# A change to a kernel

A Trainium2 kernel in raw Bass. Each change is traced through the code before it is run; then its result is given, and at the end why.

## The inputs

From the reference program:

~~~python
kernel_name = 'mk_gnn_preln_d1_gnn_r64_127d04'
~~~

The reference program's inputs, by name, type and shape:

~~~text
x: float32 [100000, 128]
src: int32 [25000]
dst: int32 [25000]
edge_weight: float32 [25000]
L0_gnn_W1: float32 [128, 256]
L0_gnn_b1: float32 [256]
L0_gnn_Wrel2: float32 [256, 256]
L0_gnn_brel2: float32 [256]
L0_gnn_Wroot2: float32 [256, 256]
L0_gnn_Wrel3: float32 [256, 128]
L0_gnn_brel3: float32 [128]
L0_gnn_Wroot3: float32 [256, 128]
L0_gnn_g0: float32 [128]
L0_gnn_be0: float32 [128]
L0_gnn_g1: float32 [256]
L0_gnn_be1: float32 [256]
L0_gnn_g2: float32 [256]
L0_gnn_be2: float32 [256]
L0_gnn_g3: float32 [128]
L0_gnn_be3: float32 [128]
~~~

## The kernel

This version passes the check below. Parts that the changes do not touch are left out, as marked.

~~~python
from contextlib import ExitStack
import concourse.bass as bass
from concourse import mybir
FP = mybir.dt.float32
FR = mybir.dt.float32r
BF = mybir.dt.bfloat16
I32 = mybir.dt.int32
ALU = mybir.AluOpType
ACT = mybir.ActivationFunctionType
AXIS = mybir.AxisListType
P = 128
C = 128
TC = C + 2
G = 8
W = P * G
EG = 4
CW = P * EG
CH = W // CW
NS = 4
ES = 2
PS = 125
# ... lines 22 to 24 left out
TILES, CHUNKS = -(-NODES // W), -(-EDGES // CW)
MASK = -3.0e38
class Phase:
# ... lines 28 to 31 left out
    def sb(self, name, shape, dt=FP):
        return self.memory.enter_context(self.nc.sbuf_tensor(f"{self.name}_{name}", shape, dt))
    def pb(self, name, banks):
        return self.memory.enter_context(self.nc.psum_tensor(f"{self.name}_{name}", [128, banks, 512], FP))
# ... lines 36 to 39 left out
    def slots(self, name, n):
        return [self.sem(f"{name}{j}") for j in range(n)]
# ... lines 42 to 57 left out
def wait_use(eng, sem, i, per=1, upto=None, base=0):
    if isinstance(i, int) and i < 0:
        return
    eng.wait_ge(sem, i * per + (base + (per if upto is None else upto)))
def pipeline(eng, rounds, streams):
# ... lines 63 to 66 left out
    extra = max(-(-lag // slots) for slots, stages in streams for lag, _ in stages)
    def round_(i):
        for turn in range(most):
            for slots, stages in streams:
# ... lines 71 to 73 left out
                for lag, step in stages:
# ... lines 75 to 87 left out
def side_by_side(ph, rounds, works):
    block = ph.start()
    def run(eng, name):
        parts = [w[name](eng) for w in works if name in w]
        if parts:
            pipeline(eng, rounds, [(slots, stages) for slots, stages, _ in parts])
# ... lines 94 to 102 left out
    @block.scalar
    def _(act):
        run(act, "scalar")
    @block.tensor
    def _(pe):
        run(pe, "tensor")
    @block.vector
    def _(dve):
        run(dve, "vector")
def before(i, j, d, slots):
    return i - (d - j + slots - 1) // slots if d > j else i, (j - d) % slots
def build(nc, x, src, dst, ew, prm, out):
    N, E = x.shape[0], src.shape[0]
    NT, EC = TILES, CHUNKS
    NP, EP = NT * W, EC * CW
    DI = -(-NT // NS)
    ET, TS = EP // P, E // PS
    TB = -(-ET // 128)
    TR = ET // TB
    FULL = N // W * W
    PL = (N - FULL) // G
    LAST = E - (ET - 1) * P
    EI = DI
    assert (N, E) == (NODES, EDGES) and E == PS * TS and ET == TB * TR and FULL + PL * G == N and NT * ES == EC * NS
    H1 = prm["W1"].shape[1]
    BN = NT * CH + EC
    def dram(name, shape, dt=FP):
        return nc.dram_tensor(name, shape, dt, kind="Internal").ap()
    h0 = dram("h0_rows", (N + EP, TC))
    h1 = dram("h1_dense", (NT, C, 2, W))
    h2 = dram("h2_dense", (NT, C, 2, W))
    h3 = dram("h3_dense", (NT, C, 1, W))
# ... lines 135 to 141 stand in the diff
    r_rs = dram("row_rsqrt_deg_dst", (E,))
    r_neg_edge = dram("row_neg_edge", (EP,), BF)
    r_out = dram("row_out_node", (E,), I32)
    def tile_of(rows, k, tail=N):
        if isinstance(k, int) and k == NT - 1 and tail < NP:
            return rows[FULL:tail, :].rearrange("(p g) c -> p g c", g=G)
        return rows[0:NP if tail == NP else FULL, :].rearrange("(t p g) c -> t p g c", p=P, g=G)[k]
    def held(k):
        return PL if isinstance(k, int) and k == NT - 1 else P
    keep = ExitStack()
    with keep:
        def sb(name, shape, dt=FP):
            return keep.enter_context(nc.sbuf_tensor(name, shape, dt))
        ident = sb("ident", [128, 128])
        ones_row = sb("ones_row", [1, 128], BF)
        zero_row = sb("zero_row", [P, 2 * TC])
        w1 = sb("w1", [C, 1, H1])
        wroot = [None, None, None, sb("wroot3", [C, 2, C])]
        wrel = [None, None, sb("wrel2", [C, 2, H1]), sb("wrel3", [C, 2, C])]
        wfold = [None, None, sb("wroot2_fold", [C, 2, H1]), sb("wroot3_fold", [C, 2, C])]
        wparts = [sb(f"wroot2_{n}", [C, 2, H1], FR) for n in ("top", "rest")]
        bias = [None] + [sb(f"bias{n}", [C, k]) for n, k in ((1, 2), (2, 2), (3, 1))]
        bfold = [None] + [sb(f"bias{n}_fold", [C, k]) for n, k in ((1, 2), (2, 2), (3, 1))]
        gam = [sb(f"gamma{n}", [C, k]) for n, k in enumerate((1, 2, 2, 1))]
        bet = [sb(f"beta{n}", [C, k]) for n, k in enumerate((1, 2, 2, 1))]
        sca = [sb(f"bn_scale{n}", [C, k]) for n, k in enumerate((1, 2, 2, 1))]
        sft = [sb(f"bn_shift{n}", [C, k]) for n, k in enumerate((1, 2, 2, 1))]
        stats = sb("bn_stats_all", [C, 2, BN, 6])
        pos_c = sb("pos_cols", [P, ET], I32)
        out_c = sb("out_cols", [P, ET], I32)
        dst_c = sb("dst_cols", [P, ET], I32)
        inv_c = sb("inv_deg_src_cols", [P, ET])
# ... lines 174 to 181 left out
        def front_sb(name, shape, dt=FP):
            return front.enter_context(nc.sbuf_tensor(name, shape, dt))
        wroot[2], wfold[1] = front_sb("wroot2", [C, 2, H1]), front_sb("w1_fold", [C, 1, H1])
        mval = front_sb("map_values", [P, ET, 2])
        src_c = front_sb("src_cols", [P, ET], I32)
        ew_c = front_sb("weight_cols", [P, ET])
        gathered = {key: [keep.enter_context(nc.semaphore(f"sw_{key}{j}")) for j in range(n)]
                    for key, n in (("map", 1), ("rows", ES), ("x", ES), ("out", 1))}
        stood = [0] * ES
        STEPS, CONSTANTS = 27, 11
        with Phase(nc, "setup") as ph:
# ... lines 193 to 198 left out
            pos_i, pos_t = ph.sb("pos_i", [PS, TS], I32), ph.sb("pos_t", [P, ET], I32)
# ... lines 200 to 213 left out
            def rows_of(eng, to, row, done):
                eng.dma_start(to[:, 0, :], row[0:TR * P].rearrange("(t p) -> t p", p=P)).then_inc(done, 16)
                eng.dma_start(to[0:TR - 1, 1, :], row[TR * P:(ET - 1) * P].rearrange("(t p) -> t p", p=P)).then_inc(done, 16)
                eng.dma_start(to[TR - 1:TR, 1, 0:LAST], row[(ET - 1) * P:E].rearrange("(t p) -> t p", t=1)).then_inc(done, 16)
# ... lines 218 to 265 left out
            def _(pool):
# ... lines 267 to 275 left out
                pool.iota(pos_t[:, :], pattern=[[P, ET]], base=0, channel_multiplier=1).then_inc(cst, 1)
# ... lines 277 to 299 left out
            def _(dve):
# ... lines 301 to 308 left out
                link(dve.tensor_tensor_scan(pa[:, :], same[:, :], zeros[:, :], 1.0, ALU.mult, ALU.add))
                link(dve.tensor_tensor_scan(sc[:, :], same[:, :], w_b[:, :], 0.0, ALU.mult, ALU.add))
# ... lines 311 to 315 left out
                link(dve.tensor_tensor_scan(crow[:, 1:PS + 1], arow[:, :], brow[:, :], 0.0, ALU.mult, ALU.add))
                dve.wait_ge(ps_, 3)
                link(dve.tensor_copy(carry[:, :], pst3[0:PS, 0, 0:1]))
                dve.tensor_tensor_scan(dif[:, :], same[:, :], w_b[:, :], carry[:, 0:1], ALU.mult, ALU.add).then_inc(fill, 1)
                dve.wait_ge(fill, 3)
                link(dve.tensor_scalar(deg[:, :], dif[:, :], 1.0, None, ALU.add))
                link(dve.tensor_scalar(root[:, :].bitcast(I32), deg[:, :].bitcast(I32), 1, None, ALU.logical_shift_right))
                link(dve.tensor_scalar(root[:, :].bitcast(I32), root[:, :].bitcast(I32), -1, RSQRT_SEED, ALU.mult, ALU.add))
                for _ in range(3):
                    link(dve.scalar_tensor_tensor(halves[:, :], root[:, :], -0.5, deg[:, :], ALU.mult, ALU.mult))
                    link(dve.tensor_tensor(halves[:, :], halves[:, :], root[:, :], ALU.mult))
                    link(dve.scalar_tensor_tensor(root[:, :], halves[:, :], 1.5, root[:, :], ALU.add, ALU.mult))
# ... lines 328 to 330 left out
                link(dve.tensor_scalar(pos_n[:, :], pos_i[:, :], float(N), None, ALU.add))
                link(dve.tensor_tensor(dif[:, :], d_b[:, :], pos_n[:, :], ALU.subtract))
                link(dve.tensor_tensor(dif[:, :], dif[:, :], last[:, :], ALU.mult))
                link(dve.tensor_tensor(sidx[:, :], dif[:, :], pos_n[:, :], ALU.add))
                link(dve.tensor_scalar(neg[:, :], last[:, :], -MASK, MASK, ALU.mult, ALU.add))
                assert done[0] == STEPS
                dve.tensor_copy(mval[:, :, 0], pos_t[:, :])
                dve.tensor_reduce(last_sum[:, :], last[:, :], AXIS.X, ALU.add).then_inc(counted, 1)
# ... lines 339 to 341 left out
                dve.tensor_scalar(neg_share[:, :], pst[0:128, 0, 0:1], float(NP - N), -1.0 / N, ALU.add, ALU.mult).then_inc(counted, 1)
# ... lines 343 to 347 left out
                link(dve.tensor_reduce(count[:, 0, :], above[:, :, :], AXIS.X, ALU.add))
                link(dve.tensor_scalar(count[:, 1, :], count[:, 0, :], float(DI - 2), None, ALU.min))
                link(dve.tensor_copy(rounds_first[:, :, :], count[:, :, :]))
                for n, t in enumerate((src_c[:, :], dst_c[:, :], ew_c[:, :], out_c[:, :], mval[:, :, 1])):
# ... lines 352 to 355 left out
                    dve.tensor_copy(t, pst4[0:P, n, 0:ET])
# ... lines 357 to 359 left out
        def norm_rows(ph, stored):
            got, mom, nrm, hn = (ph.slots(f"ln_{n}", NS) for n in ("rows", "moments", "scales", "normalised"))
            step, summed = ph.slots("ln_step", NS), ph.slots("ln_summed", NS)
            preset, kept = ph.sem("ln_preset"), ph.sem("ln_kept")
            xt, ho = ph.sb("ln_x", [P, NS, G, C]), ph.sb("ln_ho", [P, NS, G, TC])
            bs = ph.sb("ln_bs", [P, NS, G, 6])
            sm, df, q, ve, nm, rs, nb = (ph.sb(f"ln_{n}", [P, NS, G]) for n in ("sum", "dif", "q", "ve", "nmean", "rstd", "nbias"))
            ps = ph.pb("ln_ps", 1)
            def sync(sp):
                def load(i, j):
                    wait_use(sp, hn[j], i - 1)
                    k = i * NS + j
                    sp.dma_start(xt[0:held(k), j, :, :], tile_of(x, k)).then_inc(got[j], 16)
# ... lines 373 to 380 left out
            def vector(dve):
                dve.memset(ho[:, :, :, C:C + 1], float(EP)).then_inc(preset, 1)
                dve.memset(ho[:, :, :, C + 1:TC], 1.0).then_inc(preset, 1)
                def moments_of(i, j, between=None):
                    wait_use(dve, got[j], i, 16)
                    for g in range(G):
                        ins = dve.bn_stats(bs[:, j, g, :], xt[:, j, g, :])
# ... lines 388 to 392 left out
                def pair_steps(a):
                    part = slice(a, a + 2)
                    bits = lambda t: t[:, part, :].bitcast(I32)
                    v, y, t = ve[:, part, :], rs[:, part, :], df[:, part, :]
                    todo = [
                        lambda: [dve.tensor_tensor(sm[:, part, :], bs[:, part, :, 1], bs[:, part, :, 4], ALU.add),
                                 dve.tensor_tensor(df[:, part, :], bs[:, part, :, 1], bs[:, part, :, 4], ALU.subtract),
                                 dve.tensor_tensor(q[:, part, :], bs[:, part, :, 2], bs[:, part, :, 5], ALU.add)],
                        lambda: [dve.tensor_scalar(nm[:, part, :], sm[:, part, :], -0.5, None, ALU.mult),
                                 dve.tensor_scalar(q[:, part, :], q[:, part, :], 1.0 / C, EPS, ALU.mult, ALU.add),
                                 dve.scalar_tensor_tensor(df[:, part, :], df[:, part, :], 0.25, df[:, part, :], ALU.mult, ALU.mult)],
                        lambda: [dve.tensor_tensor(ve[:, part, :], q[:, part, :], df[:, part, :], ALU.add)]]
                    todo += [lambda: [dve.tensor_scalar(bits(rs), bits(ve), 1, None, ALU.logical_shift_right)],
                             lambda: [dve.tensor_scalar(bits(rs), bits(rs), -1, RSQRT_SEED, ALU.mult, ALU.add)]]
                    todo += 3 * [lambda: [dve.scalar_tensor_tensor(t, y, -0.5, v, ALU.mult, ALU.mult)],
                                 lambda: [dve.tensor_tensor(t, t, y, ALU.mult)],
                                 lambda: [dve.scalar_tensor_tensor(y, t, 1.5, y, ALU.add, ALU.mult)]]
                    todo += [lambda: [dve.tensor_tensor(nb[:, part, :], nm[:, part, :], rs[:, part, :], ALU.mult)]]
# ... lines 411 to 439 left out
            def scalar(act):
                act.wait_ge(preset, 2)
                def normalise(i, j):
# ... lines 443 to 445 left out
                    for g in range(G):
                        ins = act.activation(ho[:, j, g, 0:C], xt[:, j, g, :], ACT.Relu, bias=nb[:, j, g:g + 1], scale=rs[:, j, g:g + 1])
                    ins.then_inc(hn[j], 1)
                return NS, [(2, normalise)], None
            def tensor(pe):
                def gram(i, j):
                    wait_use(pe, hn[j], i)
                    k = i * NS + j
                    rows = held(k)
                    first, final = isinstance(k, int) and k == 0, isinstance(k, int) and k == NT - 1
                    for g in range(G):
                        ins = pe.matmul(ps[:, 0, 0:TC], ho[0:rows, j, g, 0:C], ho[0:rows, j, g, :],
# ... lines 458 to 466 left out
        def map_scatter(ph, stored):
            gate, sem = ph.sem("ms_gate"), gathered["map"][0]
            def gpsimd(pool):
                def end():
                    for t in range(ET):
                        if t % (ES * EG) == 0:
                            gated(pool, stored, t // (ES * EG), 16)
                            pool.sem_inc(gate, 1)
                        rows = P if t < ET - 1 else LAST
                        pool.indirect_dma_start(h0[:, :], bass.IndirectOffsetOnAxis(ap=out_c[0:rows, t:t + 1], axis=0),
                                                mval[0:rows, t, :], None, element_offset=C).then_inc(sem, 16)
                    pool.wait_ge(sem, 16 * ET)
                return NS, [], end
            return dict(gpsimd=gpsimd)
        def dense_rows(ph, ps):
            got, flag, msk, tu, ev, mm, rl, st, sto = (ph.slots(f"dn_{n}", NS) for n in (
                "in", "flag", "masked", "turned", "column", "product", "relu", "stat", "stored"))
            gate = ph.sem("dn_gate")
# ... lines 485 to 487 left out
            def sync(sp):
                def load(i, j):
                    wait_use(sp, tu[j], i - 1, CH)
                    sp.dma_start(ht[:, j, :, :], tile_of(h0, i * NS + j, NP)).then_inc(got[j], 16)
# ... lines 492 to 498 left out
            def tensor(pe):
                def turn(i, j):
                    wait_use(pe, msk[j], i)
                    i1, j1 = before(i, j, 1, NS)
                    for c in range(CH):
                        wait_use(pe, ev[j1], i1, CH, c + 1)
                        for g in range(EG):
                            ins = pe.transpose(ps[:, c, g * P:(g + 1) * P], ht[:, j, c * EG + g, 0:C], ident[:, :])
# ... lines 507 to 540 left out
            def vector(dve):
                def mask(i, j):
                    wait_use(dve, got[j], i, 16)
# ... lines 544 to 546 left out
                def statistics(i, j):
                    for u in range(per):
                        m, c = divmod(u, CH)
                        wait_use(dve, rl[j], i, per, u + 1)
                        dve.sem_inc(gate, 1)
# ... lines 552 to 554 left out
        def edge_rows(ph, ps):
            names = "coefficients turned column spread message scan self z dst_product dst_relu dst_stat rows rows_out in_same in_mask used"
            co_s, tu, ev, spr, msg, scn, slf, zz, mm_d, rl_d, st_d, tr, ev_t, in_s, in_m, used = (ph.slots(f"ed_{x}", ES) for x in names.split())
            half, sto_d, sto_t, sto_h = (ph.slots(f"ed_{x}", ES) for x in ("half", "dst_stored", "rows_stored", "src_stored"))
            gate, gate_c, gate_d, gate_l, z0 = (ph.sem(f"ed_{x}") for x in ("gate", "gate_coefficients", "gate_stat", "gate_load", "zero_set"))
            gat = gathered["rows"]
            ts, td = ph.sb("ed_src_rows", [P, ES, EG, TC]), ph.sb("ed_dst_rows", [P, ES, EG, TC])
            co = ph.sb("ed_coef", [P, ES, 2, EG])
            xs, ms, se, xd = (ph.sb(f"ed_{n}", [C, ES, CW]) for n in ("src", "message", "sum", "dst"))
            ss, mk = ph.sb("ed_same", [C, ES, CW], BF), ph.sb("ed_mask", [1, ES, CW], BF)
            ho, tb = ph.sb("ed_ho", [C, ES, 2, CW]), ph.sb("ed_rows", [P, ES, EG, C])
            zero = ph.sb("ed_zero", [C, 1])
            tiles = tab[1][0:EP, :].rearrange("(k g p) c -> k p g c", p=P, g=EG)
            TURN, SPREAD, FIRST, SECOND = 4, 5, 6, 7
            HALVES = 2 * ES
            def chunk(step, part=None):
                def at(i, j):
                    if part is None:
                        step(i, j // 2, j % 2)
                    elif j % 2 == part:
                        step(i, j // 2)
                return at
            def gpsimd(pool):
                def end():
                    for k in range(EC):
# ... lines 580 to 582 left out
                        pool.sem_inc(gate, 1)
                        for to, idx in ((ts, src_c), (td, dst_c)):
                            for g in range(EG):
                                t = k * EG + g
                                pool.indirect_dma_start(to[:, j, g, :], None, h0[0:N, :],
                                                        bass.IndirectOffsetOnAxis(ap=idx[:, t:t + 1], axis=0)).then_inc(gat[j], 16)
                return ES, [], end
            def sync(sp):
                def load(i, j):
# ... lines 592 to 594 left out
                    sp.sem_inc(gate_l, 1)
# ... lines 596 to 601 left out
                def store_table(i, j):
                    k = i * ES + j
                    wait_use(sp, ev_t[j], i)
                    sp.dma_start(tiles[k], tb[:, j, :, :]).then_inc(sto_t[j], 16)
# ... lines 606 to 609 left out
                def end():
                    for j in range(ES):
                        for s in (sto_h, sto_t, sto_d):
                            sp.wait_ge(s[j], 16 * uses(ES, j))
                return HALVES, [(3, chunk(load, 0)), (5, chunk(store_src, 0)), (8, chunk(store_table, 0)), (8, chunk(store_dst, 1))], end
            def tensor(pe):
                def turn(i, j, part):
                    if part == 0:
                        wait_use(pe, gat[j], i, 16 * 2 * EG)
# ... lines 619 to 622 left out
                    for g in range(EG):
                        ins = pe.transpose(ps[:, TURN, g * P:(g + 1) * P], (ts, td)[part][:, j, g, 0:C], ident[:, :])
                    ins.then_inc(tu[j], 1)
                def spread(i, j, part):
                    if part == 0:
# ... lines 628 to 632 left out
                    for g in range(EG):
                        ins = pe.transpose(ps[:, SPREAD, g * P:(g + 1) * P], co[:, j, part, g:g + 1].broadcast_to([P, C]), ident[:, :])
                    ins.then_inc(spr[j], 1)
                def table(i, j):
# ... lines 637 to 639 left out
                    for g in range(EG):
# ... lines 641 to 655 left out
            def scalar(act):
                def columns(i, j, part):
                    wait_use(act, tu[j], i, 2, part + 1)
                    if part == 0:
# ... lines 660 to 663 left out
                    act.activation((xs, xd)[part][:, j, :], ps[:, TURN, 0:CW], ACT.Identity, bias=sft[0][:, 0:1],
                                   scale=sca[0][:, 0:1]).then_inc(ev[j], 1)
                def table_out(i, j):
                    wait_use(act, sto_t[j], i - 1, 16)
                    wait_use(act, tr[j], i)
                    act.activation(tb[:, j, :, :], ps[:, FIRST, 0:EG * C].rearrange("p (g c) -> p g c", g=EG), ACT.Copy).then_inc(ev_t[j], 1)
# ... lines 670 to 676 left out
            def vector(dve):
                dve.memset(zero[:, :], 0.0).then_inc(z0, 1)
                dve.wait_ge(z0, 1)
                def coefficients(i, j):
                    at = bass.ds((i * ES + j) * EG, EG)
                    wait_use(dve, gat[j], i, 16 * 2 * EG)
                    wait_use(dve, spr[j], i - 1, 2)
                    dve.sem_inc(gate_c, 1)
# ... lines 685 to 691 left out
                def sums(i, j):
# ... lines 693 to 703 left out
                    dve.tensor_tensor_scan(se[:, j, :], ss[:, j, :], ms[:, j, :], start, ALU.mult, ALU.add).then_inc(scn[j], 1)
                def self_loop(i, j):
# ... lines 706 to 710 left out
                    dve.tensor_tensor(xd[:, j, :], xd[:, j, :], se[:, j, :], ALU.add).then_inc(zz[j], 1)
                def statistics(i, j):
                    for m in range(2):
                        wait_use(dve, rl_d[j], i, 2, m + 1)
                        dve.sem_inc(gate_d, 1)
                        dve.bn_stats(stats[:, m, NT * CH + i * ES + j, :], ho[:, j, m, :]).then_inc(st_d[j], 1)
                return HALVES, [(2, chunk(coefficients, 0)), (5, chunk(sums, 0)), (5, chunk(self_loop, 1)), (8, chunk(statistics, 1))], None
            for j in range(ES):
                stood[j] += 16 * 2 * EG * uses(ES, j)
            return dict(sync=sync, gpsimd=gpsimd, tensor=tensor, vector=vector, scalar=scalar)
        def dense_layer(ph, n, kb, mb, h_in, h_out, ps):
# ... lines 722 to 724 left out
            got, mm, rl = ph.slots("dn_in", NS), ph.slots("dn_product", NS), ph.slots("dn_relu", NS)
            st, sto, gate = ph.slots("dn_stat", NS), ph.slots("dn_stored", NS), ph.sem("dn_gate")
# ... lines 727 to 733 left out
            def sync(sp):
                def load(i, j):
                    wait_use(sp, mm[j], i - 1, per)
                    k = i * NS + j
                    sp.dma_start(hi[:, j, :, :], h_in[k]).then_inc(got[j], 16)
# ... lines 739 to 745 left out
            def tensor(pe):
                def products(i, j):
                    wait_use(pe, got[j], i, 16)
# ... lines 749 to 778 left out
            def vector(dve):
                def statistics(i, j):
                    for u in range(per):
                        m, c = divmod(u, CH)
                        wait_use(dve, rl[j], i, per, u + 1)
                        dve.sem_inc(gate, 1)
                        dve.bn_stats(stats[:, m, (i * NS + j) * CH + c, :], ho[:, j, m, c * CW:(c + 1) * CW]).then_inc(st[j], 1)
                return NS, [(ahead + 1, statistics)], None
            def vector_split(dve):
                def parts(i, j):
                    wait_use(dve, got[j], i, 16)
# ... lines 790 to 796 left out
                        wait_use(dve, spl[j], i, 2 * kb * CH, 2 * u + 1)
                        dve.tensor_tensor(rest[:, j % 2, k, cc], x_u, top_u.bitcast(FP), ALU.subtract).then_inc(spl[j], 1)
                return NS, [(late, parts)], None
            work = dict(sync=sync, tensor=tensor, scalar=scalar, vector=vector)
            return (dict(vector=vector_split), work) if split else work
        def edge_layer(ph, n, ps, slots):
            kb, mb = 2, (2, 1)[n - 2]
            ks = n - 1
            l_turn, l_src, l_sum, l_rel, l_dst, l_out = {2: (1, 2, 3, 4, 5, 6), 3: (1, 1, 2, 2, 3, 4)}[n]
            base = list(stood)
            in_a, in_b, in_c = ph.slots("ed_in_a", slots), ph.slots("ed_in_b", slots), ph.slots("ed_in_c", slots)
            copied, gate, gate_d = ph.slots("ed_copied", slots), ph.sem("ed_gate"), ph.sem("ed_gate_d")
            gate_l = ph.sem("ed_gate_load")
            gat = gathered["rows"]
            sems = "turned z src_product src_relu src_stored affine message scan rel rel_out"
            tu, zz, mm_s, rl_s, sto_s, aff, msg, scn, mm_r, ev_r = (ph.slots(f"ed_{x}", slots) for x in sems.split())
            mm_d, rl_d, st_d, sto_d, tr, ev_t, sto_t = (ph.slots(f"ed_{x}", slots) for x in
                                                        "dst_product dst_relu dst_stat dst_stored rows rows_out rows_stored".split())
            ss = ph.sb("ed_same", [C, slots, CW], BF)
            cf = ph.sb("ed_coef", [C, slots, CW])
            xa = ph.sb("ed_xa", [C, slots, kb, CW])
            se = ph.sb("ed_sum", [C, slots, kb, CW])
            hd_in = ph.sb("ed_hd", [C, slots, kb, CW])
            mk = ph.sb("ed_mask", [1, slots, CW], BF)
            ho_d = ph.sb("ed_ho", [C, slots, mb, CW])
            hsi = ph.sb("ed_hs", [C, slots, max(ks, 1), CW])
            zero = ph.sb("ed_zero", [C, 1])
            z0 = ph.sem("ed_zero_set")
            tg = ph.sb("ed_gathered", [P, slots, EG, ks * C])
            ho_s = ph.sb("ed_ho_src", [C, slots, 2, CW])
            for j in range(slots):
                stood[j] += 16 * EG * uses(slots, j)
            if n == 2:
# ... lines 830 to 836 stand in the diff
            BS, BD, BT, BG = 3, 5, 7, 2
            def sync(sp):
                def load_source(i, j):
                    k = i * slots + j
                    wait_use(sp, mm_s[j], i - 1, 2)
                    sp.dma_start(hsi[:, j, :, :], hs[n - 2][k]).then_inc(in_a[j], 16)
                    if n == 2:
                        sp.dma_start(inv[:, j, :], line(r_isrc, k)).then_inc(in_a[j], 16)
                def load_rows(i, j):
                    k = i * slots + j
                    wait_use(sp, scn[j], i - 1, kb)
                    sp.sem_inc(gate_l, 1)
                    sp.dma_start(ss[:, j, :], line(r_same, k)).then_inc(in_b[j], 16)
                    sp.dma_start(cf[:, j, :], line(r_ew, k)).then_inc(in_b[j], 16)
                def load_dst(i, j):
                    k = i * slots + j
                    wait_use(sp, mm_d[j], i - 1, mb)
                    sp.dma_start(hd_in[:, j, :, :], hd[n - 1][k]).then_inc(in_c[j], 16)
                    sp.dma_start(mk[:, j, :], by_chunk(r_neg_edge)[k]).then_inc(in_c[j], 16)
                return slots, [(l_src, load_source), (l_sum, load_rows), (l_dst, load_dst)], None
            def gpsimd(pool):
                def end():
                    for k in range(EC):
                        i, j = divmod(k, slots)
                        wait_use(pool, tu[j], i - 1, ks)
                        pool.sem_inc(gate, 1)
                        for g in range(EG):
# ... lines 864 to 876 stand in the diff
                    wait_use(pe, gat[j], i, 16 * EG, base=base[j])
                    i1, j1 = before(i, j, 1, slots)
                    wait_use(pe, zz[j1], i1, 2)
                    for g in range(EG):
                        ins = pe.transpose(ps[:, BG, g * P:(g + 1) * P], tg[:, j, g, :], ident[0:P, 0:P])
                    ins.then_inc(tu[j], 1)
                def source(i, j):
                    i1, j1 = before(i, j, 1, slots)
                    if n == 2:
                        wait_use(pe, zz[j], i, 2)
                    else:
                        wait_use(pe, in_a[j], i, 16)
                        wait_use(pe, gat[j], i, 16 * EG, base=base[j])
                    for m in range(2):
                        wait_use(pe, rl_s[j1], i1, 2, m + 1)
                        o = ps[:, BS + m, 0:CW]
                        if n == 3:
                            for g in range(EG):
                                ins = pe.matmul(ps[:, BS + m, g * P:(g + 1) * P], tg[:, j, g, m * C:(m + 1) * C], ident[0:P, 0:P],
                                                start=g == 0, stop=False, is_transpose=True, skip_group_check=True)
                            ins.then_inc(tu[j], 1)
                        for k in range(ks):
                            w = w1 if n == 2 else wfold[2]
                            ins = pe.matmul(o, w[:, k, m * C:(m + 1) * C], hsi[:, j, k, :],
                                            start=n == 2 and k == 0, stop=k == ks - 1, skip_group_check=n == 3)
                        ins.then_inc(mm_s[j], 1)
                def rel(i, j):
                    i1, j1 = before(i, j, 1, slots)
                    for m in range(mb):
                        wait_use(pe, rl_d[j1], i1, mb, m + 1)
                        for k in range(kb):
                            wait_use(pe, scn[j], i, kb, k + 1)
# ... lines 909 to 944 left out
                stages = [(l_dst, table(0))] if n < 3 else []
                stages += [(l_dst, dst)]
                stages += [(l_dst, table(1))] if n == 2 else []
                stages += [(l_turn, turn)] if n == 2 else []
                stages += [(l_src, source)] if n > 1 else []
                stages += [(l_rel, rel)] if n == 2 else []
                return slots, stages, None
            def vector(dve):
                dve.memset(zero[:, :], 0.0).then_inc(z0, 1)
                dve.wait_ge(z0, 1)
                def source_z(i, j):
# ... lines 956 to 959 left out
                    dve.tensor_tensor(hsi[:, j, 0, :], hsi[:, j, 0, :], ps[:, BG, 0:CW], ALU.add).then_inc(zz[j], 1)
                def sums(i, j):
                    wait_use(dve, in_b[j], i, 32)
                    for k in range(kb):
                        wait_use(dve, aff[j], i, kb, k + 1)
                        dve.tensor_tensor(xa[:, j, k, :], xa[:, j, k, :], cf[:, j, :], ALU.mult).then_inc(msg[j], 1)
                    if n == 2:
                        wait_use(dve, mm_r[j], i - 1, mb)
                    else:
                        wait_use(dve, mm_d[j], i - 1, mb)
                    i1, j1 = before(i, j, 1, slots)
                    wait_use(dve, scn[j1], i1, kb)
                    for k in range(kb):
                        wait_use(dve, msg[j], i, kb, k + 1)
                        fresh = isinstance(i1, int) and i1 < 0
                        start = zero[:, 0:1] if fresh else se[:, j1, k, CW - 1:CW]
                        dve.tensor_tensor_scan(se[:, j, k, :], ss[:, j, :], xa[:, j, k, :], start, ALU.mult, ALU.add).then_inc(scn[j], 1)
                def statistics(i, j):
                    for m in range(mb):
                        wait_use(dve, rl_d[j], i, mb, m + 1)
                        dve.sem_inc(gate_d, 1)
                        dve.bn_stats(stats[:, m, NT * CH + i * slots + j, :], ho_d[:, j, m, :]).then_inc(st_d[j], 1)
                stages = [(l_dst, statistics)]
                stages += [(l_turn, source_z)] if n == 2 else []
                stages += [(l_sum, sums)]
                return slots, stages, None
            def scalar(act):
                def store_source(i, j):
                    wait_use(act, rl_s[j], i, 2)
                    act.dma_start(hs[1][i * slots + j], ho_s[:, j, :, :]).then_inc(sto_s[j], 16)
                def store_dst(i, j):
                    wait_use(act, rl_d[j], i, mb)
                    act.dma_start(hd[n][i * slots + j], ho_d[:, j, :, :]).then_inc(sto_d[j], 16)
# ... lines 993 to 1006 stand in the diff
                    if n == 2:
                        wait_use(act, sto_s[j], i - 1, 16)
                    for m in range(2):
                        wait_use(act, mm_s[j], i, 2, m + 1)
                        b = bias[1] if n == 2 else bfold[2]
                        act.activation(ho_s[:, j, m, :], ps[:, BS + m, 0:CW], ACT.Relu, bias=b[:, m:m + 1]).then_inc(rl_s[j], 1)
                def affine(i, j):
                    wait_use(act, scn[j], i - 1, kb)
                    for k in range(kb):
                        wait_use(act, rl_s[j], i, 2, k + 1)
                        act.activation(xa[:, j, k, :], ho_s[:, j, k, :], ACT.Identity, bias=sft[n - 1][:, k:k + 1],
                                       scale=sca[n - 1][:, k:k + 1]).then_inc(aff[j], 1)
                def rel_out(i, j):
                    wait_use(act, tr[j], i - 1, halves)
                    for m in range(2):
                        wait_use(act, mm_r[j], i, 2, m + 1)
                        act.activation(ag[:, j, m, :], ps[:, BD + m, 0:CW], ACT.Copy).then_inc(ev_r[j], 1)
                def table_out(half):
                    def rows_out(i, j):
                        if half == 0:
                            wait_use(act, sto_t[j], i - 1, 16)
                        wait_use(act, tr[j], i, halves, half + 1)
                        act.activation(tb[:, j, half * hg:(half + 1) * hg, :],
                                       ps[0:P, BT, 0:hg * kb * C].rearrange("p (g c) -> p g c", g=hg), ACT.Copy).then_inc(ev_t[j], 1)
                    return rows_out
                def dst_relu(i, j):
                    wait_use(act, sto_d[j], i - 1, 16)
                    wait_use(act, st_d[j], i - 1, mb)
                    b = bfold[n]
                    for m in range(mb):
                        wait_use(act, mm_d[j], i, mb, m + 1)
                        act.activation(ho_d[:, j, m, :], ps[:, BD + m, 0:CW], ACT.Relu, bias=b[:, m:m + 1]).then_inc(rl_d[j], 1)
                stages = [(l_dst, table_out(0))] if n < 3 else []
                stages += [(l_dst, dst_relu)]
                stages += [(l_dst, table_out(1))] if n == 2 else []
# ... lines 1042 to 1048 stand in the diff
            ratio = groups * CW / N
            steps_to_var = blocks + 10 if n else 7
            shared = n == 1 or n == 2
            with Phase(nc, f"fold{n}") as ph:
                s, pwd, pd = ph.sem("steps"), ph.sem("pow"), ph.sem("bias")
                mv = ph.sb("mv", [C, blocks, 2])
                t1, t2, t3 = (ph.sb(f"t{k}", [C, blocks]) for k in (1, 2, 3))
                ps = ph.pb("ps", 2)
                sq = ph.sb("sq", [C, blocks])
                v3 = ph.pb("v3", 2) if shared else None
                diag = ph.sb("diag", [C, C]) if n == 0 else None
                if n == 1:
                    inv_t, turned, inv_rows, inv_out = ph.pb("inv_t", 1), ph.sem("turned"), ph.sb("inv_rows", [TR, TB, P]), ph.sem("inv_out")
                    evicted = ph.sem("evicted")
                block = ph.start()
                @block.scalar
                def _(act):
                    if n == 1:
                        act.wait_ge(turned, TB)
                        for b in range(TB):
                            act.activation(inv_rows[:, b, :], inv_t[0:TR, 0, b * P:(b + 1) * P], ACT.Copy).then_inc(evicted, 1)
                        act.wait_ge(evicted, TB)
                        act.dma_start(r_isrc.rearrange("(b t p) -> t b p", b=TB, p=P), inv_rows[:, :, :]).then_inc(inv_out, 16)
                        act.wait_ge(inv_out, 16)
                @block.vector
                def _(dve):
                    done = [0]
                    def link(ins):
                        done[0] += 1
                        ins.then_inc(s, 1)
                        dve.wait_ge(s, done[0])
                    if n == 0:
                        link(dve.tensor_tensor(diag[:, :], moments[:, 0:C], ident[:, :], ALU.mult))
                        link(dve.tensor_reduce(t2[:, :], diag[:, :], AXIS.X, ALU.add))
# ... lines 1083 to 1085 left out
                    else:
                        for b in range(blocks):
                            dve.bn_aggr(mv[:, b, :], stats[:, b, 0:groups, :].rearrange("p g s -> p (g s)")).then_inc(s, 1)
# ... lines 1089 to 1092 left out
                        link(dve.tensor_tensor(t2[:, :], var, t1[:, :], ALU.add))
                        link(dve.tensor_scalar(t2[:, :], t2[:, :], ratio, None, ALU.mult))
                        link(dve.tensor_scalar(t1[:, :], mean, ratio, None, ALU.mult))
                    if n:
                        link(dve.scalar_tensor_tensor(t1[:, :], quiet[n][:, :], neg_share[:, 0:1], t1[:, :], ALU.mult, ALU.add))
                        link(dve.tensor_tensor(sq[:, :], quiet[n][:, :], quiet[n][:, :], ALU.mult))
                        link(dve.scalar_tensor_tensor(t2[:, :], sq[:, :], neg_share[:, 0:1], t2[:, :], ALU.mult, ALU.add))
# ... lines 1100 to 1103 left out
                    link(dve.tensor_scalar(t2[:, :], t2[:, :], 0.0, EPS, ALU.max, ALU.add))
# ... lines 1105 to 1117 left out
                    for m in range(b_in.shape[1]):
                        dve.wait_ge(pd, m + 1)
                        link(dve.tensor_tensor(b_out[:, m:m + 1], b_in[:, m:m + 1], ps[:, m, 0:1], ALU.add))
                    if n == 0:
                        link(dve.tensor_scalar(quiet[1][:, :], b_out[:, :], 0.0, None, ALU.max))
                    if shared:
                        nb = b_in.shape[1]
                        for m in range(nb):
                            dve.wait_ge(pd, nb + m + 1)
                            link(dve.scalar_tensor_tensor(quiet[n + 1][:, m:m + 1], v3[:, m, 0:1], b_out[:, m:m + 1], zeros_c[:, :], ALU.add, ALU.max))
                @block.gpsimd
                def _(pool):
                    pool.wait_ge(s, steps_to_var)
                    pool.tensor_tensor(t3[:, :], t2[:, :], mhalf[:, 0:blocks], ALU.pow).then_inc(pwd, 1)
                @block.tensor
                def _(pe):
                    if n == 1:
                        for b in range(TB):
                            pe.transpose(inv_t[0:TR, 0, b * P:(b + 1) * P], inv_c[:, b * TR:(b + 1) * TR], ident[:, :]).then_inc(turned, 1)
                    if weight is None:
                        return
                    pe.wait_ge(s, steps_to_var + 3)
                    for m in range(b_in.shape[1]):
                        for k in range(blocks):
                            ins = pe.matmul(ps[:, m, 0:1], weight[:, k, m * C:(m + 1) * C], sft[n][:, k:k + 1],
                                            start=k == 0, stop=k == blocks - 1)
                        ins.then_inc(pd, 1)
                    if shared:
                        pe.wait_ge(s, steps_to_var + 3 + blocks)
                        for m in range(b_in.shape[1]):
                            for k in range(2):
                                ins = pe.matmul(v3[:, m, 0:1], folded[:, k, m * C:(m + 1) * C], quiet[n][:, k:k + 1], start=k == 0, stop=k == 1)
                            ins.then_inc(pd, 1)
        def output(ph, name, slots, groups, bank0, ps):
            dense = name == "od"
# ... lines 1153 to 1174 stand in the diff
                    sp.dma_start(tile_of(out, k), ot[0:held(k), j, :, :]).then_inc(sto[j], 16)
                def end():
                    for j in range(slots):
                        sp.wait_ge(sto[j], 16 * uses(slots, j))
# ... lines 1179 to 1184 stand in the diff
                            gated(pool, dense_stored, k // ES, 16)
                        pool.sem_inc(gate, 1)
                        for t in range(k * EG, (k + 1) * EG):
                            rows = P if t < ET - 1 else LAST
                            pool.indirect_dma_start(out[:, :], bass.IndirectOffsetOnAxis(ap=out_c[0:rows, t:t + 1], axis=0),
                                                    rows_dst[0:rows, t, :], None).then_inc(gathered["out"][0], 16)
                    pool.wait_ge(gathered["out"][0], 16 * ET)
                return slots, [], None if dense else end
            def scalar(act):
                def affine(i, j):
                    wait_use(act, got[j], i, 16)
                    act.activation(hi[:, j, :], hi[:, j, :], ACT.Identity, bias=sft[3][:, 0:1], scale=sca[3][:, 0:1]).then_inc(aff[j], 1)
                return slots, [(0, affine)], None
            def tensor(pe):
                def turn(i, j):
                    wait_use(pe, aff[j], i)
                    i2, j2 = before(i, j, 2, slots)
                    wait_use(pe, sm[j2], i2, banks)
                    for b in range(banks):
                        for g in range(gb):
                            e = (b * gb + g) * P
                            ins = pe.transpose(ps[0:P, bank0 + (j % 2) * banks + b, g * C:(g + 1) * C], hi[:, j, e:e + P], ident[:, :])
                        ins.then_inc(tr[j], 1)
# ... lines 1208 to 1214 stand in the diff
                        wait_use(dve, tr[j], i, banks, b + 1)
# ... lines 1216 to 1222 stand in the diff
            stored = ph.slots("ln_stored", NS)
            side_by_side(ph, DI, [norm_rows(ph, stored), map_scatter(ph, stored)])
        fold(0, 1, 0, w1, wfold[1], bias[1], bfold[1])
        with Phase(nc, "l1") as ph:
            ps = ph.pb("ps", 8)
            side_by_side(ph, DI, [edge_rows(ph, ps), dense_rows(ph, ps)])
        fold(1, 2, BN, wroot[2], wfold[2], bias[2], bfold[2])
        front.close()
        with Phase(nc, "l2") as ph:
            ps = ph.pb("ps", 8)
            splitting, dense = dense_layer(ph, 2, 2, 2, h1, h2, ps)
            side_by_side(ph, DI, [splitting, edge_layer(ph, 2, ps, ES), dense])
        fold(2, 2, BN, wroot[3], wfold[3], bias[3], bfold[3])
        with Phase(nc, "l3") as ph:
            ps = ph.pb("ps", 8)
            side_by_side(ph, DI, [edge_layer(ph, 3, ps, ES), dense_layer(ph, 3, 2, 1, h2, h3, ps)])
        fold(3, 1, BN, None, None, None, None)
        with Phase(nc, "out") as ph:
            ps = ph.pb("ps", 6)
            rows_dst = ph.sb("rows_dst", [P, ET, C])
            dense_stored = ph.slots("od_stored", NS)
            side_by_side(ph, DI, [output(ph, "od", NS, G, 0, ps), output(ph, "oe", ES, EG, 4, ps)])
def kernel(**inputs):
    import numpy as np
    import concourse.bacc as bacc
    from concourse.bass_utils import run_bass_kernel_spmd as run
    nc = bacc.Bacc("TRN2", target_bir_lowering=False, num_devices=1)
    arrays, aps = {}, {}
    for name in inputs:
        a = np.ascontiguousarray(inputs[name])
        arrays["in_" + name] = a
        aps[name] = nc.dram_tensor("in_" + name, a.shape, mybir.dt.from_np(a.dtype), kind="ExternalInput").ap()
# ... lines 1255 to 1260 left out
~~~

## The check

Each version is built for the chip and then run in the instruction-level simulator with its race detector on. The run must end, and the outputs must be finite and agree with the reference within bounds. A version can fail by a data race, a semaphore race, a deadlock, NaN or inf, wrong values, a read of memory that it has not written, or a refusal by the build. The simulator fills memory that was never written with NaN and refuses most reads of bytes that still belong to an earlier tile.

## Change 1, to the kernel above

~~~diff
--- before.py
+++ after.py
@@ -135,7 +135,6 @@
     hs = [dram(f"h{n}_src", (EC, C, k, CW)) for n, k in ((0, 1), (1, 2))]
     hd = [None] + [dram(f"h{n}_dst", (EC, C, k, CW)) for n, k in ((1, 2), (2, 2), (3, 1))]
     tab = [None] + [dram(f"agg_rows{n}", (EP + P, k * C)) for n, k in ((1, 1), (2, 2))]
-    x_dst = dram("x_dst", (EC, P, EG, C))
     r_same = dram("row_same", (EP,), BF)
     r_ew = dram("row_weight", (EP,))
     r_isrc = dram("row_inv_deg_src", (EP,))
@@ -830,7 +829,6 @@
                 inv = ph.sb("ed_inv", [C, slots, CW])
                 ag = ph.sb("ed_rel", [C, slots, 2, CW])
                 tb = ph.sb("ed_rows", [P, slots, EG, kb * C])
-                xr, x_in, x_out = ph.sb("ed_x_rows", [P, slots, EG * C]), gathered["x"], ph.slots("ed_x_stored", slots)
                 tiles = tab[n][0:EP, :].rearrange("(t g p) c -> t p g c", p=P, g=EG)
                 halves = kb
                 hg = EG // halves
@@ -864,13 +862,6 @@
                             t = k * EG + g
                             pool.indirect_dma_start(tg[:, j, g, :], None, tab[n - 1][:, :],
                                                     bass.IndirectOffsetOnAxis(ap=pos_c[:, t:t + 1], axis=0)).then_inc(gat[j], 16)
-                        if n == 2:
-                            wait_use(pool, x_out[j], i - 1, 16)
-                            pool.sem_inc(gate, 1)
-                            for g in range(EG):
-                                t = k * EG + g
-                                pool.indirect_dma_start(xr[:, j, g * C:(g + 1) * C], None, x[:, :],
-                                                        bass.IndirectOffsetOnAxis(ap=dst_c[:, t:t + 1], axis=0)).then_inc(x_in[j], 16)
                 return slots, [], end
             def tensor(pe):
                 def turn(i, j):
@@ -993,14 +984,11 @@
                 def store_table(i, j):
                     wait_use(act, ev_t[j], i, halves)
                     act.dma_start(tiles[i * slots + j], tb[:, j, :, :]).then_inc(sto_t[j], 16)
-                def store_x(i, j):
-                    wait_use(act, x_in[j], i, 16 * EG)
-                    act.dma_start(x_dst[i * slots + j].rearrange("p g c -> p (g c)"), xr[:, j, :]).then_inc(x_out[j], 16)
                 def end():
                     for j in range(slots):
                         act.wait_ge(sto_d[j], 16 * uses(slots, j))
                         if n == 2:
-                            for s in (sto_t, sto_s, x_out):
+                            for s in (sto_t, sto_s):
                                 act.wait_ge(s[j], 16 * uses(slots, j))
                 def source_relu(i, j):
                     wait_use(act, aff[j], i - 1, kb)
@@ -1042,7 +1030,7 @@
                 stages += [(l_src, source_relu), (l_src, affine)]
                 stages += [(l_rel, rel_out)] if n == 2 else []
                 stages += [(l_src + 1, store_source)] if n == 2 else []
-                stages += [(l_out, store_table), (2, store_x)] if n == 2 else []
+                stages += [(l_out, store_table)] if n == 2 else []
                 return slots, stages + [(l_out, store_dst)], end
             return dict(sync=sync, gpsimd=gpsimd, tensor=tensor, vector=vector, scalar=scalar)
         def fold(n, blocks, groups, weight, folded, b_in, b_out):
@@ -1153,22 +1141,20 @@
             banks = max(groups // EG, 1)
             gb = groups // banks
             h_in = h3 if dense else hd[3]
-            got, gx = ph.slots(f"{name}_in", slots), ph.slots(f"{name}_x", slots)
+            got, gx = ph.slots(f"{name}_in", slots), ph.slots(f"{name}_x", slots) if dense else gathered["x"]
             aff, tr, sm = (ph.slots(f"{name}_{n}", slots) for n in ("affine", "turned", "summed"))
             sto, gate = dense_stored, ph.sem(f"{name}_gate")
             hi = ph.sb(f"{name}_hi", [C, slots, groups * P])
-            xt = ph.sb(f"{name}_xt", [P, slots, groups, C])
+            xt = ph.sb(f"{name}_xt", [P, slots, groups, C]) if dense else None
             ot = ph.sb(f"{name}_ot", [P, slots, groups, C]) if dense else None
             def sync(sp):
                 def load(i, j):
                     k = i * slots + j
                     wait_use(sp, tr[j], i - 1, banks)
                     sp.dma_start(hi[:, j, :], h_in[k].rearrange("c a w -> c (a w)")).then_inc(got[j], 16)
-                    wait_use(sp, sm[j], i - 1, banks)
                     if dense:
+                        wait_use(sp, sm[j], i - 1, banks)
                         sp.dma_start(xt[0:held(k), j, :, :], tile_of(x, k)).then_inc(gx[j], 16)
-                    else:
-                        sp.dma_start(xt[:, j, :, :], x_dst[k]).then_inc(gx[j], 16)
                 def store(i, j):
                     k = i * slots + j
                     wait_use(sp, sm[j], i, banks)
@@ -1179,6 +1165,9 @@
                 return slots, [(0, load)] + ([(slots - 1, store)] if dense else []), end if dense else None
             def gpsimd(pool):
                 def end():
+                    for t in range(ET):
+                        pool.indirect_dma_start(rows_dst[:, t, :], None, x[:, :],
+                                                bass.IndirectOffsetOnAxis(ap=dst_c[:, t:t + 1], axis=0)).then_inc(gx[t // EG % slots], 16)
                     for k in range(EC):
                         pool.wait_ge(sm[k % slots], k // slots + 1)
                         if k % ES == 0:
@@ -1208,7 +1197,7 @@
                 return slots, [(0, turn)], None
             def vector(dve):
                 def add(i, j):
-                    wait_use(dve, gx[j], i, 16)
+                    wait_use(dve, gx[j], i, 16 if dense else 16 * EG)
                     if dense:
                         wait_use(dve, sto[j], i - 1, 16)
                     for b in range(banks):
@@ -1216,7 +1205,7 @@
                         part = slice(b * gb, (b + 1) * gb)
                         rows = ot[:, j, part, :] if dense else rows_dst[:, bass.ds((i * slots + j) * groups, groups), :]
                         dve.tensor_tensor(rows, ps[0:P, bank0 + (j % 2) * banks + b, 0:gb * C].rearrange("p (g c) -> p g c", g=gb),
-                                          xt[:, j, part, :], ALU.add).then_inc(sm[j], 1)
+                                          xt[:, j, part, :] if dense else rows, ALU.add).then_inc(sm[j], 1)
                 return slots, [(0, add)], None
             return dict(sync=sync, gpsimd=gpsimd, scalar=scalar, tensor=tensor, vector=vector)
         with Phase(nc, "norm") as ph:
~~~

### Trace

1. The hunks, in order.
- DRAM `x_dst` is deleted.
- In l2, SBUF `xr`, the alias `x_in` of `gathered["x"]`, and the slots `x_out` are deleted.
- The l2 Pool block loses the wait on `x_out[j]`, a `gate` increment, and four gathers per chunk.
- l2 scalar loses `store_x` and the `x_out` entry of its end waits.
- The stage `(2, store_x)` goes from l2's list.
- In `output`, `gx` for "oe" becomes `gathered["x"]`, and `xt` exists only for dense. The non-dense load of `x_dst` goes, and the `sm` wait in `load` moves under `if dense`.
- Pool in "oe" gets ET gathers of `x` rows straight into `rows_dst`, incrementing `gx[t // EG % slots]`.
- The DVE wait becomes `16 * EG` per use for "oe".
- The add's second operand becomes `rows`, in place.

2. Removal in l2. Are any names left dangling? `store_x`, `x_in`, `x_out`, `xr` and `x_dst` all go together in the printed lines. `l_out` is 6 for n == 2, so dropping a stage of lag 2 does not reduce the largest lag. The waits that leave are `x_out` on Pool, `x_in` on ACT, and `x_out` at ACT's end; all guard only `xr` and `x_dst`. The `tg` gathers keep their own `wait_use(pool, tu[j], i - 1, ks)`. Pool's `gate` gets fewer increments, and no printed line waits on it. Nothing is lost in l2.

3. Names and lifetime in the out phase. `gathered` comes from `keep`, so its semaphores outlive the phases; it has `("x", ES)`, two semaphores, and "oe" has `slots` = ES = 2. With the l2 use gone, they start the out phase at their initial value, and no `base` is needed. `dst_c` is in `keep` too, not in `front`, so `front.close()` does not free it. `rows_dst` is `[P, ET, C]`, made in the out phase before `output` is called. The ET columns are EC * EG, since EP = EC * CW and ET = EP // P.

4. Sources and padding. The gather reads all 128 partitions of `dst_c[:, t:t + 1]`, including the last tile's pad rows. The removed l2 gather read `x` by the same columns, and `edge_rows` reads `h0[0:N, :]` by them too, so those indices already serve an N-row table. Every byte of `rows_dst` gets a gathered value before the add, provided the wait is good.

5. Operands of the add. `ps[...]` is in PSUM and `rows` in SBUF, so only one tensor input comes from PSUM. Output and second input are the identical view, element for element, so the in-place form reads each element before writing it. SBUF shrinks by "oe"'s `xt`, 2 * 4 * 128 * 4 = 4096 bytes per partition, and grows nowhere. This closes without a rule being broken.

6. Load's lost wait. `load` in "oe" used `sm` only to protect `xt`. `hi` is still protected by `wait_use(sp, tr[j], i - 1, banks)`. Closed by that line.

7. Deadlock? Pool issues ET gathers with no wait, then waits on `sm[k % slots]` for the scatters. DVE needs gathers and `tr`; `tr` needs `aff` and `sm` of earlier turns. Nothing before the gathers waits on Pool's later code. The last use on slot j asks for 64 times its number of chunks, which is exactly what Pool supplies. No cycle appears.

8. Counts of `gx`, by hand. t = 0..3 give k = 0 and increment `gx[0]`: 4 * 16 = 64. t = 4..7 give `gx[1]` 64. t = 8..11 give k = 2, again `gx[0]`, total 128. DVE for i = 0, j = 0 waits for 64; for i = 1, j = 0 it waits for 128, matching chunk 2. Totals agree.

9. Do totals identify the chunk? `wait_ge(gx[0], 64)` is meant to certify t = 0..3. Pool puts no wait between t = 3 and t = 8, so the twelve gathers t = 0..11, and those beyond, can be in flight together. The four of chunk 0 and the four of chunk 2 share `gx[0]`. The Trainium skill's DMA page states that a DMA's 16 increments come from engines finishing independently, that two DMAs in flight sharing a semaphore can let a wait pass before the earlier one has fully landed, and that each in-flight slot needs its own semaphore. Thus 63 increments from chunk 0 plus one early engine of chunk 2 make 64.

10. Does a reuse occur at all? It needs EC > 2. `rows_of` fills `to[:, 0, :]` and `to[0:TR - 1, 1, :]`, so TB is 2; with TB = -(-ET // 128), ET exceeds 128, hence EC exceeds 32. Each semaphore is therefore reused at least 16 times. At a middle trip, i = 8, j = 0, DVE waits for 576, while later chunks of slot 0 may already be adding.

11. Does some other line hold Pool back? In the old l2 code, `wait_use(pool, x_out[j], i - 1, 16)` came before the next gather on slot j; `x_out` followed ACT's wait on `x_in`, so a chunk was consumed before its semaphore was incremented again. That wait is deleted and no counterpart stands in the new loop. The other printed gather in l2 keeps its `tu` wait. The scatters and `map_scatter` share one semaphore freely, but wait only on the total 16 * ET, which is unambiguous. The new waits are on partial totals.

12. Is same-queue issue an order? All gathers leave from Pool, but the skill says a later DMA on the same queue is not ordered in its writes after an earlier one, and nothing orders the 16 engines. So the queue does not repair the wait. The consequence could also be an add reading `rows_dst` bytes whose gather is unlanded, with the gather later overwriting the sum; but that follows from the wait being ambiguous.

13. Remaining place: the scatter reads `rows_dst` after `sm`, which follows the add. It is sound only if the add's own wait is sound.

14. Weighing. Names, bounds, legality, counts and liveness close. The fault is that intermediate waits on `gx[j]` can be met by increments of several unordered chunks. It exists on every build, because no line orders later increments after the DVE wait, while stale data depends on timing. The forecast is a semaphore race, with a data race on `rows_dst` as the second reading.

Verdict before the run: it fails with a semaphore race (chance of passing: 11 in 100).

### Result

The version failed with a semaphore race.

~~~text
SemaphoreRace: DVE (I-15300) waits for semaphore $103 sw_x0 >= 64, which can be met by Pool (I-13074) (incremented it to 16), Pool (I-13077) (incremented it to 32), Pool (I-13080) (incremented it to 48), Pool (I-13083) (incremented it to 64) and also by Pool (I-13146) (incremented it to 208), Pool (I-13149) (incremented it to 224), Pool (I-13152) (incremented it to 240), Pool (I-13155) (incremented it to 256): on hardware the wait may pass after either.
~~~

## Trying a fix

Step 9 found this: `sw_x0` is `gx[0]`. I-13074 to I-13083 are chunk 0's four gathers (16 to 64); I-13146 to I-13155 bring 208 to 256, slot 0's fourth use, chunk 6. A wait on the slot's previous total before each chunk's gathers supplies the missing order.

~~~diff
--- before.py
+++ after.py
@@ -1167,4 +1167,7 @@
                 def end():
                     for t in range(ET):
+                        if t % EG == 0:
+                            wait_use(pool, gx[t // EG % slots], t // (EG * slots) - 1, 16 * EG)
+                            pool.sem_inc(gate, 1)
                         pool.indirect_dma_start(rows_dst[:, t, :], None, x[:, :],
                                                 bass.IndirectOffsetOnAxis(ap=dst_c[:, t:t + 1], axis=0)).then_inc(gx[t // EG % slots], 16)
~~~

Before chunk k, Pool waits for 64 * (k // 2) on its slot, so every later increment comes after all those that the DVE wait counts. The first use of each slot skips the wait, and later ones depend only on gathers already issued, so no cycle arises. No line printed waits on `gate`, and no memory is added. The remaining risk is a fault hidden behind the first one, such as a data race at the in-place add or the scatter. Chance of passing: 88 in 100.

The patched version passed the check.

The run confirms that a wait per slot closes the reported race and that the check finds no second fault behind it; the patched version was not run on a chip. The patch cures the fault. It gives up the overlap of gathers from different chunks of one slot, while the two slots can still overlap. The run does not show that the added `pool.sem_inc(gate, 1)` is needed.

## Why change 1 failed

The deciding rule is on the Trainium skill's DMA page: a DMA's engines finish independently, so a partial count on a semaphore shared by several DMAs in flight does not certify the earliest one. Before the change, `wait_use(pool, x_out[j], i - 1, 16)` kept the next gathers on a slot behind the use of the last ones. A chip could be harmed, depending on timing: the page reports stale data in this pattern from one trn2 test program, and a late gather could overwrite a sum.

The trace in hindsight. Steps 8, 9 and 11 decided it: partial totals on a shared semaphore, no Pool wait, and the removed wait in l2.

Step 10, "reused at least 16 times": more than 32 chunks guarantees at least 16 uses of each semaphore, so 15 reuses for slot 1.

Step 11, "The scatters and `map_scatter` share one semaphore": they use two, `gathered["out"][0]` and `gathered["map"][0]`; each is waited on only at 16 * ET.

The result confirms step 9's ambiguity, with a later chunk than the one the step used. The data race on `rows_dst` in step 12 would have the same cause, and the patched version, which adds only the per-slot wait and a `gate` increment, passes without one.

To carry over. When DMAs are moved and their semaphores are reused, check for each wait on a partial count that every increment it does not count is ordered after the wait, or after all the increments that it counts. A wait that gave this order may be among the deleted lines.
